# A change to a kernel

A Trainium2 kernel in raw Bass. Each change is traced through the code before it is run; then its result is given, and at the end why.

## The inputs

The reference program's inputs, by name, type and shape:

~~~text
x: float32 [2500, 256]
src: int32 [40000]
dst: int32 [40000]
edge_attr_64: float32 [40000, 64]
edge_type_8: int32 [40000]
edge_weight: float32 [40000]
L0_gnn_basis: float32 [4, 256, 256]
L0_gnn_comp: float32 [8, 4]
L0_gnn_loop_weight: float32 [256, 256]
L0_gnn_bias_param: float32 [256]
L0_ffn_router_w1: float32 [256, 128]
L0_ffn_router_b1: float32 [128]
L0_ffn_router_w2: float32 [128, 6]
L0_ffn_router_b2: float32 [6]
L0_ffn_expert_w1: float32 [6, 256, 256]
L0_ffn_expert_b1: float32 [6, 256]
L0_ffn_expert_w2: float32 [6, 256, 256]
L0_ffn_expert_b2: float32 [6, 256]
L0_ffn_expert_w3: float32 [6, 256, 256]
L0_ffn_expert_b3: float32 [6, 256]
L1_gnn_Wq: float32 [256, 256]
L1_gnn_bq: float32 [256]
L1_gnn_Wk: float32 [256, 256]
L1_gnn_bk: float32 [256]
L1_gnn_Wv: float32 [256, 256]
L1_gnn_bv: float32 [256]
L1_gnn_We: float32 [64, 32]
L1_gnn_be: float32 [32]
L1_gnn_Wo: float32 [256, 256]
L1_gnn_bo: float32 [256]
L1_gnn_ln1_g: float32 [256]
L1_gnn_ln1_b: float32 [256]
L1_gnn_ln2_g: float32 [256]
L1_gnn_ln2_b: float32 [256]
L1_gnn_W1: float32 [256, 1024]
L1_gnn_b1: float32 [1024]
L1_gnn_W2: float32 [1024, 256]
L1_gnn_b2: float32 [256]
L1_gnn_alpha: float32 [1]
L1_gnn_beta: float32 [1]
L1_ffn_router_w: float32 [8, 256]
L1_ffn_w1: float32 [8, 256, 256]
L1_ffn_b1: float32 [8, 256]
L1_ffn_w2: float32 [8, 256, 256]
L1_ffn_b2: float32 [8, 256]
~~~

## The kernel

This version passes the check below. Parts that the changes do not touch are left out, as marked.

~~~python
from contextlib import ExitStack
import concourse.bass as bass
from concourse import mybir
P = 128
N = 2500
NT = -(-N // P)
NP = NT * P
BT = 4
BLK = BT * P
NB = NP // BLK
D = 256
DK = D // P
E = 40000
G = 8
ET = -(-E // (P * G)) * G
EP = ET * P
W = 32
XS = NP // W
KS = ET + XS
ACCW = NP + W
# ... lines 21 to 23 left out
E0 = 6
E1 = 8
H = 8
DH = D // H
ED = 64
FF = 4 * D
FK = FF // P
# ... lines 31 to 36 stand in the diff
ALU = mybir.AluOpType
ACT = mybir.ActivationFunctionType
AX = mybir.AxisListType
COLS = {"rb1": 1, "eb1": 2 * E0, "eb2": 2 * E0, "ln1_g": 2, "ln1_b": 2, "ln2_g": 2, "ln2_b": 2,
        "bo": 2, "gb1": FK, "mb1": 2 * E1}
ROWS = {"bias0": D, "rb2": E0, "qkvb": 3 * D, "b2": D, "alpha": 1, "beta": 1, "comp": NREL * NBASE}
# ... lines 43 to 48 left out
COL, NCOL = places(COLS)
ROW, NROW = places(ROWS)
class Tally:
    def __init__(self, sem, i=0, per=0, base=0):
        self.sem, self.i, self.per, self.n, self.base = sem, i, per, 0, base
    def at(self, n):
        return self.i * self.per + (self.base + n)
    def mark(self, ins):
        ins.then_inc(self.sem, 1)
        self.n += 1
    def wait(self, eng):
        eng.wait_ge(self.sem, self.at(self.n))
    def close(self):
        assert self.n == self.per, (self.n, self.per)
def settle(eng):
    eng.nop(nofuse=True)
def ds(a, n):
# ... lines 66 to 87 stand in the diff
        lastS = m.sb("lastS", [P, ET])
        spanF = m.sb("spanF", [P, ET])
        spanI = m.sb("spanI", [P, ET], I32)
        moreI = m.sb("moreI", [P, ET], I32)
        more = m.sb("more", [P, ET])
        upto = m.sb("upto", [P, ET])
        past = m.sb("past", [P, ET])
        sel = m.sb("sel", [P, ET])
        pidx = m.sb("pidx", [P, 1])
        tidx = m.sb("tidx", [P, ET])
        xt = m.sb("xt", [P, 8])
        winx = m.sb("winx", [P, XS])
# ... lines 100 to 109 stand in the diff
        extra_turned = m.sem("extra_turned")
# ... lines 111 to 138 stand in the diff
                nc.gpsimd.iota(tidx[:, :], [[1, ET]], base=0, channel_multiplier=0, **kw)
                nc.gpsimd.iota(g.rev[:, :], [[-1, E1]], base=E1, channel_multiplier=0, **kw)
                nc.gpsimd.iota(g.tile[:, 0:ET], [[1, ET]], base=0, channel_multiplier=0)
                nc.gpsimd.memset(g.srcI[:, ET:KS + G], 0).then_inc(shapes_ready, 1)
# ... lines 143 to 161 stand in the diff
                    t.wait(dve)
                    for b in range(NBASE):
                        c = ROW["comp"][0] + r * NBASE + b
                        ins = nc.vector.scalar_tensor_tensor(out=g.coef[:, 0:ET, b], in0=hit[:, :], scalar=g.rows[:, c:c + 1],
                                                             in1=g.coef[:, 0:ET, b], op0=ALU.mult, op1=ALU.add)
# ... lines 167 to 209 left out
                nc.vector.tensor_copy(pickl[:, :], xt[:, 7:8].to_broadcast([P, P])).then_inc(extra_ready, 1)
# ... lines 211 to 216 left out
                over = dve.value_load(g.over[0:1, 0:1], min_val=0, max_val=2 * NP)
                with dve.If(over):
                    with dve.Fori(0, XS) as k:
                        tl = dve.value_load(g.tile[0:1, ds(k + ET, 1)], min_val=0, max_val=ET - 1)
                        nc.vector.tensor_tensor(g.dstrel[:, ds(k + ET, 1)], dstF[:, ds(tl, 1)], winx[:, ds(k, 1)], ALU.subtract)
                        nc.vector.tensor_copy(g.coef[:, ds(k + ET, 1), :], g.coef[:, ds(tl, 1), :])
                        nc.vector.tensor_copy(g.srcI[:, ds(k + ET, 1)], g.srcI[:, ds(tl, 1)]).then_inc(moved, 1)
                    dve.wait_ge(moved, XS)
            @block.tensor
            def _(pe):
                pe.wait_ge(picks_ready, 1)
                pe.wait_ge(dst_ready, 1)
                nc.tensor.matmul(psF[:, 0:ET], pick0[:, :], dstF[:, :], start=True, stop=True)
                nc.tensor.matmul(psL[:, 0:ET], pickl[:, :], dstF[:, :], start=True, stop=True).then_inc(ends_ready, 1)
                pe.wait_ge(extra_ready, 1)
                nc.tensor.matmul(psX[:, 0:P], pick0[:, :], g.ident[:, :], start=True, stop=True)
                nc.tensor.matmul(psX[:, P:2 * P], pickl[:, :], g.ident[:, :], start=True, stop=True).then_inc(extra_turned, 1)
# ... lines 234 to 241 left out
def norm_dve(nc, dve, g, nm, t, i, per, k, src, dst, done=None):
# ... lines 243 to 245 left out
        ins = nc.vector.bn_stats(nm.stat[:, q, :], src(q))
# ... lines 247 to 250 left out
        ins = nc.vector.bn_aggr(nm.mv[:, q, :], nm.stat[:, q, :])
# ... lines 252 to 256 left out
        ins = nc.vector.tensor_scalar(dst(q), src(q), nm.mv[:, q, 0:1], nm.rstd[:, q:q + 1], ALU.subtract, ALU.mult)
# ... lines 258 to 269 left out
def stage_self_loop(nc, d, g):
    with ExitStack() as ctx:
# ... lines 272 to 277 left out
        ch = m.sem("chain")
        xn_ready = m.sem("xn_ready")
        turned = m.sem("turned")
        xnT_ready = m.sem("xnT_ready")
        y_ready = m.sem("y_ready")
        stored = m.sem("stored")
# ... lines 284 to 300 left out
            def _(act):
                with act.Fori(0, NB) as i:
                    norm_act(nc, act, g, nm, i, 1, 0)
                    act.wait_ge(turned, i + 1)
                    nc.scalar.copy(xnT[:, :, :], psT[:, :, :]).then_inc(xnT_ready, 1)
            @block.tensor
            def _(pe):
                with pe.Fori(0, NB) as i:
                    pe.wait_ge(xn_ready, i + 1)
                    turn(nc, g, psT, lambda q: xn[:, q, :]).then_inc(turned, 1)
                    pe.wait_ge(xnT_ready, i + 1)
                    for q in range(BT):
                        for k in range(DK):
                            ins = nc.tensor.matmul(psY[:, q, :], xnT[:, k, q * P:(q + 1) * P], g.loopw[:, k, :],
                                                   start=(k == 0), stop=(k == DK - 1))
                    ins.then_inc(y_ready, 1)
            @block.sync
            def _(sp):
                with sp.Fori(0, NB) as i:
                    sp.wait_ge(xn_ready, i + 1)
                    sp.dma_start(d.xn[ds(i * BLK, BLK), :].rearrange("(t p) c -> p t c", p=P), xn[:, :, :]).then_inc(stored, 16)
                sp.wait_ge(stored, 16 * NB)
# ... lines 323 to 339 left out
def edge_loops(nc, eng, g, body):
    with eng.Fori(0, ET // G) as i:
        body(i)
    over = eng.value_load(g.over[0:1, 0:1], min_val=0, max_val=2 * NP)
# ... lines 344 to 346 left out
def stage_gather0(nc, d, g):
    with ExitStack() as ctx:
# ... lines 349 to 351 left out
        oh = m.sb("oh", [P, 2, 4, W])
# ... lines 353 to 360 left out
        cleared = m.sem("cleared")
        with nc.Block() as block:
            @block.scalar
            def _(act):
                first_indices(nc, g, ixs, copied)
                edge_loops(nc, act, g, lambda i: index_copies(nc, act, g, ixs, got, copied, i))
            @block.gpsimd
            def _(pool):
                edge_loops(nc, pool, g, lambda i: gathers(nc, pool, g, xg, ixs, d.xn, got, copied, z_ready, 1, i))
            @block.vector
            def _(dve):
# ... lines 372 to 385 left out
                def body(i):
                    for b in range(G):
                        w = dve.value_load(g.win[0:1, ds(i * G + b, 1)], min_val=0, max_val=NP)
                        dve.wait_ge(z_ready, i * G + (G + b + 1))
                        dve.wait_ge(z_added, i * G + (b + 4))
                        z = g.ZT[:, :, :, ds(w, W)]
                        nc.vector.tensor_tensor(z, psZ[:, b % 4, 0:DK * NBASE * W].rearrange("p (k b w) -> p k b w", k=DK, b=NBASE),
                                                z, ALU.add).then_inc(z_added, 1)
                        if b % 4 == 3:
                            build(i + 1, b // 4)
# ... lines 396 to 399 left out
            def _(pe):
                free_at_first(nc, g, psZ[0:32, 0, 0:32], z_ready, G)
                def body(i):
# ... lines 403 to 414 left out
def stage_bases(nc, d, g):
    with ExitStack() as ctx:
# ... lines 417 to 422 left out
        turned = m.sem("turned")
# ... lines 424 to 444 left out
            def _(act):
                with act.Fori(0, NB) as i:
                    for o in range(DK):
                        act.wait_ge(sums_ready, i * 2 + (o + 1))
                        act.wait_ge(turned, i + 1)
                        nc.scalar.copy(aT[:, o, :], psA[:, o, :]).then_inc(aT_ready, 1)
            @block.vector
            def _(dve):
                nc.vector.memset(g.spare[0:1, 2:3], 0.0).then_inc(added, 1)
                with dve.Fori(0, NB) as i:
                    dve.wait_ge(turned, i + 2)
                    xb = g.x[:, ds(i * BT, BT), :]
                    nc.vector.tensor_tensor(xb, psB[:, :, :], xb, ALU.add).then_inc(added, 1)
def gates_dve(nc, dve, g, r, t, i, n, psL, bias, last):
# ... lines 459 to 461 left out
    def spread(v):
# ... lines 463 to 490 left out
def mix_dve(nc, dve, r, t, n, g1, g2, done):
    def spread(v):
# ... lines 493 to 511 left out
def stage_experts0(nc, d, g):
# ... lines 513 to 515 left out
    with ExitStack() as ctx:
# ... lines 517 to 531 left out
        psC = m.ps("psC", [P, BT, D])
# ... lines 533 to 539 left out
        with nc.Block() as block:
            @block.vector
            def _(dve):
# ... lines 543 to 546 left out
                with dve.Fori(0, NB) as i:
# ... lines 548 to 577 left out
                    for q in range(BT):
                        dve.wait_ge(s.qkv_made, i * BT + (q + 1))
                        R = (psA if q % 2 == 0 else psB)[:, :, :].rearrange("p a c -> p (a c)")
# ... lines 581 to 587 left out
            def _(act):
                with act.Fori(0, NB) as i:
# ... lines 590 to 594 left out
                    for n, (what, e) in enumerate(order):
                        if what == "C":
                            continue
                        for o in range(DK):
                            src, ready, h, done, b = (psA, s.a_ready, h1, s.h1_ready, "eb1") if what == "A" else \
# ... lines 600 to 624 left out
            def _(pe):
                pe.wait_ge(g.weights0, 16 * 3 * E0)
                pe.wait_ge(g.qkv_loaded, 48)
                with pe.Fori(0, NB) as i:
# ... lines 629 to 635 left out
                    for what, e in order:
# ... lines 637 to 653 left out
                        if what == "C":
                            pe.wait_ge(s.h2_ready, i * (2 * E0) + (2 * e + 2))
                            for q in range(BT):
                                if q % 2 == 0:
                                    pe.wait_ge(s.c_used, i * (E0 * BT) + (e * BT + q + 2))
# ... lines 659 to 668 left out
                        if (what, e) == ("B", 1):
                            pe.wait_ge(s.gate_ready, i + 1)
                            pe.wait_ge(s.c_used, i * (E0 * BT) + BT)
# ... lines 672 to 682 left out
                    turn(nc, g, psW, lambda q: xn[:, q, :]).then_inc(s.turned, 1)
                    pe.wait_ge(s.xT_ready, i * 2 + 2)
                    for q in range(BT):
                        R = psA if q % 2 == 0 else psB
# ... lines 687 to 694 left out
            def _(sp):
                load_later(sp, d, g, s.stored)
                with sp.Fori(0, NB) as i:
                    sp.wait_ge(s.qkv_ready, i * BT + 2 * BT)
                    for j, table in ((1, d.k), (2, d.v)):
                        sp.dma_start(table[ds(i * BLK, BLK), :].rearrange("(t p) c -> p t c", p=P),
                                     qkv[:, :, j * D:(j + 1) * D]).then_inc(s.stored, 16)
                    sp.wait_ge(s.q3_ready, i + 1)
                    sp.dma_start(d.q3[ds(i * (3 * BLK), 3 * BLK), :].rearrange("(t p s) c -> p t s c", p=P, s=3),
                                 q3[:, :, :, :]).then_inc(s.stored, 16)
                sp.wait_ge(s.stored, 48 * NB + 16)
def load_later(sp, d, g, stored):
    for j, w in enumerate((d.wq, d.wk, d.wv)):
        sp.dma_start(g.wqkv[:, :, j * D:(j + 1) * D], w.rearrange("(k p) o -> p k o", p=P)).then_inc(g.qkv_loaded, 16)
    sp.dma_start(d.q3[3 * NP:3 * ACCW, :], g.none[0:3 * W, :]).then_inc(stored, 16)
    for dst, src in ((g.f1[:, :, :], d.f1.rearrange("(k p) o -> p k o", p=P)), (g.f2[:, :, :], d.f2.rearrange("(k p) o -> p k o", p=P)),
# ... lines 711 to 713 left out
        sp.dma_start(dst, src).then_inc(g.loaded1, 16)
N_LOADED1 = 8
def stage_scores(nc, d, g):
    with ExitStack() as ctx:
# ... lines 718 to 721 left out
        eft = m.sb("eft", [ED + 1, 2, 4 * P])
# ... lines 723 to 731 left out
        eft_got = [m.sem(f"eft_got{h}") for h in range(2)]
# ... lines 733 to 735 left out
        (s.copied, s.oh3_ready, s.turned, s.ohT_ready, s.ep_made, s.ep_ready, s.q_ready, s.with_ep, s.product,
         s.s_ready, s.ones) = (m.sem(n) for n in names)
        with nc.Block() as block:
            @block.scalar
            def _(act):
                first_indices(nc, g, ixs, s.copied)
                nc.scalar.copy(g.spare[0:1, 12:13], g.eps[0:1, 0:1]).then_inc(s.ohT_ready, 1)
                nc.scalar.copy(g.spare[0:1, 13:14], g.eps[0:1, 0:1]).then_inc(s.ep_ready, 1)
                def body(i):
                    index_copies(nc, act, g, ixs, got, s.copied, i)
                    for h in range(2):
                        act.wait_ge(s.turned, i * 2 + (h + 3))
                        act.wait_ge(s.q_ready, i * 2 + (h + 1))
                        nc.scalar.copy(ohT[:, h, :], psT[h][0:3 * W, 0:4 * P]).then_inc(s.ohT_ready, 1)
                        act.wait_ge(s.ep_made, i * 2 + (h + 3))
                        act.wait_ge(s.with_ep, i * 2 + (h + 1))
                        nc.scalar.copy(epb[:, h, :, :].rearrange("p t c -> p (t c)"), psE[:, 0:4 * DH]).then_inc(s.ep_ready, 1)
                edge_loops(nc, act, g, body)
            @block.gpsimd
            def _(pool):
# ... lines 756 to 781 stand in the diff
                nc.vector.memset(g.spare[0:1, 1:2], 0.0).then_inc(s.with_ep, 2)
                nc.vector.memset(g.spare[0:1, 2:3], 0.0).then_inc(s.product, 2)
                nc.vector.memset(g.spare[0:1, 3:4], 0.0).then_inc(s.s_ready, 1)
                def build(i, h):
                    dve.wait_ge(s.turned, i * 2 + (h + 1))
                    nc.vector.tensor_tensor(oh3[:, h, :, :], g.iota3[:, :].unsqueeze(1).to_broadcast([P, 4, 3 * W]),
                                            g.dstrel[:, ds(i * G + 4 * h, 4)].unsqueeze(2).to_broadcast([P, 4, 3 * W]),
                                            ALU.is_equal).then_inc(s.oh3_ready, 1)
                def body(i):
                    for h in range(2):
# ... lines 792 to 795 left out
                        nc.vector.tensor_tensor(prod[:, h, :, :].rearrange("p t (a c) -> p t a c", c=DH),
                                                kg[:, 4 * h:4 * h + 4, :].rearrange("p t (a c) -> p t a c", c=DH),
                                                epb[:, h, :, :].unsqueeze(2).to_broadcast([P, 4, H, DH]), ALU.add).then_inc(s.with_ep, 1)
                        dve.wait_ge(s.with_ep, i * 2 + (h + 3))
                        dve.wait_ge(s.q_ready, i * 2 + (h + 3))
                        nc.vector.tensor_tensor(prod[:, h, :, :], prod[:, h, :, :], psQ[:, 4 * h:4 * h + 4, :], ALU.mult).then_inc(s.product, 1)
                        dve.wait_ge(s.product, i * 2 + (h + 3))
                        nc.vector.tensor_reduce(g.S[:, ds(i * G + 4 * h, 4), :].rearrange("p t a -> p (t a)"),
                                                prod[:, h, :, :].rearrange("p t (a c) -> p (t a) c", c=DH), AX.X, ALU.add).then_inc(s.s_ready, 1)
# ... lines 805 to 810 left out
                over = dve.value_load(g.over[0:1, 0:1], min_val=0, max_val=2 * NP)
                with dve.If(over):
                    with dve.Fori(ET // G, KS // G) as i:
                        body(i)
                    dve.wait_ge(s.s_ready, 2 * KS // G + 1)
                    with dve.Fori(0, XS) as k:
                        tl = dve.value_load(g.tile[0:1, ds(k + ET, 1)], min_val=0, max_val=ET - 1)
                        Sd = g.S[:, ds(tl, 1), :]
                        nc.vector.tensor_tensor(Sd, Sd, g.S[:, ds(k + ET, 1), :], ALU.add).then_inc(s.s_ready, 1)
                        dve.wait_ge(s.s_ready, k + (2 * KS // G + 2))
# ... lines 821 to 824 left out
            def _(pe):
                pe.wait_ge(s.ones, 1)
# ... lines 827 to 830 left out
                def body(i):
                    for h in range(2):
# ... lines 833 to 836 left out
                        ins.then_inc(s.turned, 1)
                        pe.wait_ge(eft_got[h], i * 64 + 64)
# ... lines 839 to 851 left out
def stage_maximum(nc, d, g):
    NG = -(-ET // P)
    GT = [min(P, ET - P * j) for j in range(NG)]
    L = NG * H * P
    with ExitStack() as ctx:
        m = Mem(nc, ctx, "max")
        R = m.sb("R", [P, NG, H, P])
        M1 = m.sb("M1", [P, NG, H, P])
        flags = m.sb("flags", [P, L + 1])
# ... lines 861 to 863 left out
        same = m.sb("same", [H, ET])
# ... lines 865 to 869 left out
        ps = m.ps("ps", [P, 6, 512])
        psS = m.ps("psS", [P, 512])
        psR = m.ps("psR", [P, 512])
        ch, tn, pk, bk = m.sem("chain"), m.sem("turned"), m.sem("picked"), m.sem("back")
# ... lines 874 to 876 left out
        with nc.Block() as block:
            @block.tensor
            def _(pe):
# ... lines 880 to 889 left out
                for way in range(2):
                    pe.wait_ge(bk, 2 + 2 * way)
                    X, c = (M1, P - 1) if way == 0 else (M1, 0)
# ... lines 893 to 905 left out
            def _(dve):
                t = Tally(ch)
                T = [0]
                def turned(n=1):
# ... lines 910 to 934 left out
                for way in range(2):
# ... lines 936 to 962 left out
                    src = R[:, :, :, c]
# ... lines 964 to 976 left out
            def _(act):
                act.wait_ge(bk, 7)
                nc.scalar.activation(g.S[:, 0:ET, :], g.S[:, 0:ET, :], ACT.Exp)
def stage_gather1(nc, d, g):
    with ExitStack() as ctx:
# ... lines 982 to 984 left out
        oh = m.sb("oh", [P, 2, 4, W])
# ... lines 986 to 990 left out
        (s.copied, s.oh_ready, s.pv_ready, s.o_ready, s.o_added, s.cleared, s.moved) = (m.sem(n) for n in names)
        with nc.Block() as block:
            @block.scalar
            def _(act):
                first_indices(nc, g, ixs, s.copied)
                edge_loops(nc, act, g, lambda i: index_copies(nc, act, g, ixs, got, s.copied, i))
            @block.gpsimd
            def _(pool):
                edge_loops(nc, pool, g, lambda i: gathers(nc, pool, g, vg, ixs, d.v, got, s.copied, s.pv_ready, 4, i))
            @block.vector
            def _(dve):
# ... lines 1002 to 1005 left out
                over = dve.value_load(g.over[0:1, 0:1], min_val=0, max_val=2 * NP)
                with dve.If(over):
                    with dve.Fori(0, XS) as k:
                        tl = dve.value_load(g.tile[0:1, ds(k + ET, 1)], min_val=0, max_val=ET - 1)
# ... lines 1010 to 1016 left out
                def body(i):
# ... lines 1018 to 1039 left out
            def _(pe):
                free_at_first(nc, g, psO[0:32, 3, 0:32], s.o_ready, 2)
                def body(i):
                    for h in range(2):
                        pe.wait_ge(s.oh_ready, i * 2 + (h + 1))
                        pe.wait_ge(s.pv_ready, i * 2 + (h + 3))
                        pe.wait_ge(s.o_added, i * G + (4 * h + 1))
                        for j in range(4):
                            for c in range(3):
                                ins = nc.tensor.matmul(psO[0:VG, h, (j * 3 + c) * W:(j * 3 + c + 1) * W], pv[:, h, j, c * VG:(c + 1) * VG],
                                                       oh[:, h, j, :], start=True, stop=True)
                        ins.then_inc(s.o_ready, 1)
# ... lines 1052 to 1074 left out
            def _(pool):
                nc.gpsimd.memset(head[:, :, :], 1.0).then_inc(s.head_ready, 1)
                pool.wait_ge(s.head_ready, 1)
                first = DH * (D - 2 * VG)
                nc.gpsimd.affine_select(out=head[:, :, :], in_=head[:, :, :], compare_op=ALU.is_ge, fill=0.0, base=first,
                                        pattern=[[VG, 3], [1, VG]], channel_multiplier=-DH).then_inc(s.head_ready, 1)
                pool.wait_ge(s.head_ready, 2)
                nc.gpsimd.affine_select(out=head[:, :, :], in_=head[:, :, :], compare_op=ALU.is_ge, fill=0.0, base=DH - 1 - first,
                                        pattern=[[-VG, 3], [-1, VG]], channel_multiplier=DH).then_inc(s.head_ready, 1)
            @block.sync
            def _(sp):
                for w_sb, w in ((g.mw1, d.mw1), (g.mw2, d.mw2)):
                    for e in range(E1):
                        sp.dma_start(w_sb[:, e, :, :], w[e].rearrange("(k p) o -> p k o", p=P)).then_inc(g.weights1, 16)
# ... lines 1089 to 1171 left out
def stage_experts1(nc, d, g):
# ... lines 1173 to 1175 left out
    with ExitStack() as ctx:
# ... lines 1177 to 1182 left out
        spare = m.sb("spare", [1, DH])
# ... lines 1184 to 1186 left out
        psC = m.ps("psC", [P, BT, D])
# ... lines 1188 to 1192 left out
        with nc.Block() as block:
            @block.vector
            def _(dve):
# ... lines 1196 to 1198 left out
                with dve.Fori(0, NB) as i:
# ... lines 1200 to 1216 left out
                    dve.wait_ge(s.stored, i * 16 + 16)
                    nc.vector.tensor_tensor(acc[:, :, :], psW[:, :, :].rearrange("p a c -> p (a c)").rearrange("p (t c) -> p t c", t=BT),
                                            xn[:, :, :], ALU.add).then_inc(s.acc_ready, 1)
                    dve.wait_ge(s.acc_ready, i + 2)
                    for e in range(E1):
                        for q in range(BT):
# ... lines 1223 to 1225 left out
                            nc.vector.scalar_tensor_tensor(out=acc[:, q, :], in0=psC[:, q, :], scalar=r.gate[:, q, e:e + 1],
                                                           in1=acc[:, q, :], op0=ALU.mult, op1=ALU.add).then_inc(s.c_used, 1)
                    dve.wait_ge(s.c_used, i * (E1 * BT) + (E1 * BT + BT))
                    nc.vector.tensor_tensor(acc[:, :, :], acc[:, :, :], g.x[:, ds(i * BT, BT), :], ALU.add).then_inc(s.out_ready, 1)
                    t.close()
            @block.scalar
            def _(act):
                with act.Fori(0, NB) as i:
                    norm_act(nc, act, g, nm, i, 1, 0)
                    act.wait_ge(s.turned, i + 1)
# ... lines 1236 to 1238 left out
                    for e in range(E1):
# ... lines 1240 to 1243 left out
                        if e == 1:
                            act.wait_ge(s.gate_turned, i + 1)
                            nc.scalar.copy(r.gateT[:, :], psC[0:E1, 0:2, :].rearrange("p a c -> p (a c)")).then_inc(s.gateT_ready, 1)
            @block.tensor
            def _(pe):
                pe.wait_ge(g.weights1, 16 * 2 * E1)
                with pe.Fori(0, NB) as i:
                    pe.wait_ge(s.acc_ready, i + 1)
                    pe.wait_ge(s.xn_ready, i + 1)
                    turn(nc, g, psW, lambda q: xn[:, q, :]).then_inc(s.turned, 1)
# ... lines 1254 to 1290 left out
            def _(sp):
                sp.dma_start(spare[:, :], d.be).then_inc(s.stored, 16)
                with sp.Fori(0, NB) as i:
                    sp.wait_ge(s.out_ready, i + 1)
                    sp.dma_start(d.out[ds(i * BLK, BLK), :].rearrange("(t p) c -> p t c", p=P), acc[:, :, :]).then_inc(s.stored, 16)
                sp.wait_ge(s.stored, 16 * NB + 16)
class Names:
# ... lines 1298 to 1304 stand in the diff
    "wo": ([D, D], F32), "f1": ([D, FF], F32), "f2": ([FF, D], F32), "rt": ([D, E1], F32),
    "mw1": ([E1, D, D], F32), "mw2": ([E1, D, D], F32), "mb2": ([E1, D], F32),
# ... lines 1307 to 1318 stand in the diff
        g.identb = m.sb("identb", [P, P], BF16)
        g.iota = m.sb("iota", [P, W])
        g.iota3 = m.sb("iota3", [P, 3 * W])
        g.rev = m.sb("rev", [P, E1])
        g.eps = m.sb("eps", [P, 1])
        g.spare = m.sb("spare", [1, 16])
        g.none = m.sb("none", [P, D], BF16)
        g.cols = m.sb("cols", [P, NCOL])
        g.rows = m.sb("rows", [P, NROW])
        g.x = m.sb("x", [P, NT, D])
        g.srcI = m.sb("srcI", [P, KS + G], I32)
        g.ew = m.sb("ew", [P, ET])
        g.dstF = m.sb("dstF", [P, ET])
        g.dstrel = m.sb("dstrel", [P, KS + G])
# ... lines 1333 to 1338 stand in the diff
        g.b3 = m.sb("b3", [E0, D])
        g.experts = m.sb("experts", [P, 3 * E0, DK, D])
        g.w1, g.w2, g.w3 = (g.experts[:, j * E0:(j + 1) * E0, :, :] for j in range(3))
        g.mw1, g.mw2 = (g.experts[:, j * E1:(j + 1) * E1, :, :] for j in range(2))
        with ExitStack() as sums:
            ms = Mem(nc, sums, "z0")
# ... lines 1345 to 1350 stand in the diff
            if stages >= 2:
                stage_gather0(nc, d, g)
                stage_bases(nc, d, g)
        if stages < 3:
            debug_out(nc, d, g, stages)
# ... lines 1356 to 1388 left out
def debug_out(nc, d, g, stages, what=None, tiles=NT):
    with ExitStack() as ctx:
        s = ctx.enter_context(nc.semaphore("dbg"))
        with nc.Block() as block:
            @block.sync
            def _(sp):
                sp.dma_start(d.out[0:tiles * P, :].rearrange("(t p) c -> p t c", p=P), (g.x if what is None else what)[:, 0:tiles, :]).then_inc(s, 16)
                sp.wait_ge(s, 16)
                sp.wait_ge(g.weights0, 16 * 3 * E0)
                if stages >= 3:
                    sp.wait_ge(g.loaded1, 16 * N_LOADED1)
                if stages == 5:
                    sp.wait_ge(g.weights1, 16 * 2 * E1)
def edge_columns(a, pad):
    import numpy as np
    return np.ascontiguousarray(np.concatenate([a, np.full(EP - E, pad, a.dtype)]).reshape(ET, P).T)
def layout(i):
    import numpy as np
    def cat(names, shape):
        return np.concatenate([np.asarray(i[n]).reshape(shape) for n in names], axis=1)
    x = np.asarray(i["x"])
    out = {
        "x": np.concatenate([x, np.zeros((NP - N, D), x.dtype)]),
        "src": edge_columns(np.asarray(i["src"]), 0), "dst": edge_columns(np.asarray(i["dst"]), N),
# ... lines 1413 to 1419 stand in the diff
    out["cols"] = np.ascontiguousarray(np.concatenate([np.asarray(i[col[n]]).reshape(-1, P) for n in COLS]).T)
    row = {"bias0": ["L0_gnn_bias_param"], "rb2": ["L0_ffn_router_b2"], "qkvb": ["L1_gnn_bq", "L1_gnn_bk", "L1_gnn_bv"],
           "b2": ["L1_gnn_b2"], "alpha": ["L1_gnn_alpha"], "beta": ["L1_gnn_beta"], "comp": ["L0_gnn_comp"]}
    out["rows"] = np.concatenate([cat(row[n], (1, -1)) for n in ROWS], axis=1)
    for name, source in {"basis": "L0_gnn_basis", "loopw": "L0_gnn_loop_weight", "rw1": "L0_ffn_router_w1", "rw2": "L0_ffn_router_w2",
                         "w1": "L0_ffn_expert_w1", "w2": "L0_ffn_expert_w2", "w3": "L0_ffn_expert_w3", "b3": "L0_ffn_expert_b3",
                         "wq": "L1_gnn_Wq", "wk": "L1_gnn_Wk", "wv": "L1_gnn_Wv", "we": "L1_gnn_We", "wo": "L1_gnn_Wo",
                         "f1": "L1_gnn_W1", "f2": "L1_gnn_W2", "mw1": "L1_ffn_w1", "mw2": "L1_ffn_w2", "mb2": "L1_ffn_b2"}.items():
        out[name] = np.asarray(i[source])
    out["be"] = np.asarray(i["L1_gnn_be"]).reshape(1, DH)
# ... lines 1430 to 1438 left out
~~~

## The check

Each version is built for the chip and then run in the instruction-level simulator with its race detector on. The run must end, and the outputs must be finite and agree with the reference within bounds. A version can fail by a data race, a semaphore race, a deadlock, NaN or inf, wrong values, a read of memory that it has not written, or a refusal by the build. The simulator fills memory that was never written with NaN and refuses most reads of bytes that still belong to an earlier tile.

## Change 1, to the kernel above

~~~diff
--- before.py
+++ after.py
@@ -31,6 +31,7 @@
 EPS = 1e-5
 VG = 88
 BIG = 3.0e38
+LINE = EP // P
 F32 = mybir.dt.float32
 BF16 = mybir.dt.bfloat16
 I32 = mybir.dt.int32
@@ -66,22 +67,223 @@
     return bass.ds(a, n)
 class Mem:
     def __init__(self, nc, ctx, prefix):
-        self.nc, self.ctx, self.prefix = nc, ctx, prefix
+        self.nc, self.ctx, self.prefix, self.cleared = nc, ctx, prefix, []
     def sb(self, name, shape, dt=F32):
         return self.ctx.enter_context(self.nc.sbuf_tensor(f"{self.prefix}_{name}", list(shape), dt))
     def ps(self, name, shape, dt=F32):
         return self.ctx.enter_context(self.nc.psum_tensor(f"{self.prefix}_{name}", list(shape), dt))
+    def cleared_sem(self, name):
+        self.cleared.append(self.nc.alloc_semaphore(name=f"{self.prefix}_{name}"))
+        return self.cleared[-1]
+    def clear(self):
+        self.nc.clear_and_free_semaphores(self.cleared)
     def sem(self, name):
         return self.ctx.enter_context(self.nc.semaphore(f"{self.prefix}_{name}"))
+def stage_load(nc, d, g):
+    with ExitStack() as ctx:
+        m = Mem(nc, ctx, "load")
+        ahead = m.sb("ahead", [P, LINE + 1], I32)
+        down = m.sb("down", [P, LINE])
+        downs = m.sb("downs", [P, 1])
+        ones = m.sb("ones", [P, 1])
+        count = m.sb("count", [1, 1])
+        diag = m.sb("diag", [P, P])
+        psC = m.ps("psC", [P, 512])
+        loaded, line_loaded, chain = m.cleared_sem("loaded"), m.cleared_sem("line_loaded"), m.cleared_sem("chain")
+        diag_ready, downs_ready, counted = m.cleared_sem("diag_ready"), m.cleared_sem("downs_ready"), m.cleared_sem("counted")
+        with nc.Block() as block:
+            @block.sync
+            def _(sp):
+                sp.dma_start(ahead[:, :], d.line).then_inc(line_loaded, 16)
+                for dst, src in ((g.dstI[:, :], d.dst), (g.typI[:, :], d.typ), (g.srcI[:, 0:ET], d.src),
+                                 (g.ew[:, :], d.ew), (g.cols[:, :], d.cols),
+                                 (g.rows[:, :], d.rows.to_broadcast([P, NROW]))):
+                    sp.dma_start(dst, src).then_inc(loaded, 16)
+                for b in range(NB):
+                    sp.dma_start(g.x[:, b * BT:(b + 1) * BT, :],
+                                 d.x[b * BLK:(b + 1) * BLK, :].rearrange("(t p) c -> p t c", p=P)).then_inc(loaded, 16)
+                sp.dma_start(g.basis[:, :, :, :], d.basis.rearrange("b (k p) o -> p b k o", p=P)).then_inc(loaded, 16)
+                sp.dma_start(g.loopw[:, :, :], d.loopw.rearrange("(k p) o -> p k o", p=P)).then_inc(loaded, 16)
+                sp.dma_start(g.rw1[:, :, :], d.rw1.rearrange("(k p) o -> p k o", p=P)).then_inc(loaded, 16)
+                sp.dma_start(g.rw2[:, :], d.rw2).then_inc(loaded, 16)
+                sp.dma_start(g.b3[:, :], d.b3).then_inc(loaded, 16)
+                for w_sb, w in ((g.w1, d.w1), (g.w2, d.w2), (g.w3, d.w3)):
+                    for e in range(E0):
+                        sp.dma_start(w_sb[:, e, :, :], w[e].rearrange("(k p) o -> p k o", p=P)).then_inc(g.weights0, 16)
+                sp.wait_ge(line_loaded, 16)
+                sp.wait_ge(loaded, 16 * (6 + NB + 5))
+            @block.gpsimd
+            def _(pool):
+                nc.gpsimd.iota(diag[:, :], [[-1, P]], base=0, channel_multiplier=1,
+                               allow_small_or_imprecise_dtypes=True).then_inc(diag_ready, 1)
+            @block.vector
+            def _(dve):
+                t = Tally(chain)
+                nc.vector.memset(ones[:, :], 1.0)
+                nc.vector.memset(g.eps[:, :], EPS)
+                dve.wait_ge(diag_ready, 1)
+                nc.vector.tensor_scalar(g.ident[:, :], diag[:, :], 0.0, None, ALU.is_equal)
+                nc.vector.tensor_scalar(g.identb[:, :], diag[:, :], 0.0, None, ALU.is_equal)
+                dve.wait_ge(line_loaded, 16)
+                t.mark(nc.vector.tensor_tensor(down[:, :], ahead[:, 0:LINE], ahead[:, 1:LINE + 1], ALU.is_gt))
+                t.wait(dve)
+                nc.vector.tensor_reduce(downs[:, :], down[:, :], AX.X, ALU.add).then_inc(downs_ready, 1)
+                dve.wait_ge(counted, 1)
+                t.mark(nc.vector.tensor_copy(count[:, :], psC[0:1, 0:1]))
+                t.wait(dve)
+                nc.vector.tensor_scalar(g.flags[:, 0:1], count[:, :], 0.0, None, ALU.is_gt)
+                nc.vector.tensor_scalar(g.flags[:, 1:2], count[:, :], 0.0, None, ALU.is_equal)
+            @block.tensor
+            def _(pe):
+                pe.wait_ge(downs_ready, 1)
+                nc.tensor.matmul(psC[0:1, 0:1], downs[:, :], ones[:, :], start=True, stop=True).then_inc(counted, 1)
+        m.clear()
+def stage_sort(nc, d, g):
+    RN = 512
+    with ExitStack() as ctx:
+        m = Mem(nc, ctx, "sort")
+        nodes = m.sb("nodes", [P, NP])
+        oh = m.sb("oh", [P, NP], BF16)
+        junk = m.sb("junk", [P, NP])
+        base = m.sb("base", [P, NP])
+        hist = m.sb("hist", [P, NP])
+        onesb = m.sb("onesb", [P, P], BF16)
+        below = m.sb("below", [P, P])
+        same = m.sb("same", [P, P])
+        wide = m.sb("wide", [P, P])
+        dstF = m.sb("dstF", [P, ET])
+        col = m.sb("col", [P, 1])
+        part = m.sb("part", [P, 3])
+        rank = m.sb("rank", [P, ET])
+        place = m.sb("place", [P, 1], I32)
+        rec = m.sb("rec", [P, 4 + P])
+        efT = m.sb("efT", [ED, P])
+        psR = m.ps("psR", [P, NP])
+        psD = m.ps("psD", [P, 512])
+        shapes_ready, chain, zeroed = m.cleared_sem("shapes_ready"), m.cleared_sem("chain"), m.cleared_sem("zeroed")
+        wide_ready, spread, seen, counted = m.cleared_sem("wide_ready"), m.cleared_sem("spread"), m.cleared_sem("seen"), m.cleared_sem("counted")
+        ef_got, rec_ready, scattered = m.cleared_sem("ef_got"), m.cleared_sem("rec_ready"), m.cleared_sem("scattered")
+        chain2, chain3, back, turned, efT_ready, stored = (m.cleared_sem(n) for n in
+                                                           ("chain2", "chain3", "back", "turned", "efT_ready", "stored"))
+        with nc.Block() as block:
+            @block.gpsimd
+            def _(pool):
+                with pool.If(pool.value_load(g.flags[0:1, 0:1], min_val=0, max_val=1)):
+                    kw = dict(allow_small_or_imprecise_dtypes=True)
+                    nc.gpsimd.iota(nodes[:, :], [[1, NP]], base=0, channel_multiplier=0, **kw)
+                    nc.gpsimd.iota(below[:, :], [[-1, P]], base=0, channel_multiplier=1, **kw).then_inc(shapes_ready, 1)
+                    with pool.Fori(0, ET) as t:
+                        pool.wait_ge(rec_ready, t + 1)
+                        settle(pool)
+                        nc.gpsimd.indirect_dma_start(d.sorted[:, :], bass.IndirectOffsetOnAxis(ap=place[:, 0:1], axis=0),
+                                                     rec[:, 0:4 + ED], None).then_inc(scattered, 16)
+                    pool.wait_ge(scattered, 16 * ET)
+            @block.sync
+            def _(sp):
+                with sp.If(sp.value_load(g.flags[0:1, 0:1], min_val=0, max_val=1)):
+                    sp.wait_ge(zeroed, 1)
+                    sp.dma_start(rec[:, 4:4 + ED], d.ef[0:P, :]).then_inc(ef_got, 16)
+                    with sp.Fori(1, ET) as t:
+                        sp.wait_ge(scattered, t * 16)
+                        settle(sp)
+                        sp.dma_start(rec[:, 4:4 + ED], d.ef[ds(t * P, P), :]).then_inc(ef_got, 16)
+                    sp.wait_ge(ef_got, 16 * ET)
+                    sp.wait_ge(scattered, 16 * ET)
+                    with sp.Fori(0, ET) as t:
+                        sp.wait_ge(chain3, t + 1)
+                        settle(sp)
+                        sp.dma_start(rec[:, 0:4 + ED], d.sorted[ds(t * P, P), :]).then_inc(back, 16)
+                        sp.wait_ge(efT_ready, t + 1)
+                        settle(sp)
+                        sp.dma_start(d.efs[:, ds(t * P, P)], efT[:, :]).then_inc(stored, 16)
+                    sp.wait_ge(back, 16 * ET)
+                    sp.wait_ge(stored, 16 * ET)
+            @block.vector
+            def _(dve):
+                with dve.If(dve.value_load(g.flags[0:1, 0:1], min_val=0, max_val=1)):
+                    nc.vector.memset(onesb[:, :], 1.0)
+                    nc.vector.memset(rec[:, :], 0.0).then_inc(zeroed, 1)
+                    nc.vector.memset(hist[:, :], 0.0)
+                    nc.vector.memset(g.spare[0:1, 0:1], 0.0).then_inc(chain, 1)
+                    dve.wait_ge(shapes_ready, 1)
+                    nc.vector.tensor_scalar(junk[:, 0:P], below[:, :], 0.0, None, ALU.is_gt).then_inc(zeroed, 1)
+                    dve.wait_ge(zeroed, 2)
+                    nc.vector.tensor_copy(below[:, :], junk[:, 0:P])
+                    nc.vector.tensor_copy(dstF[:, :], g.dstI[:, :]).then_inc(zeroed, 1)
+                    dve.wait_ge(zeroed, 3)
+                    with dve.Fori(0, ET) as i:
+                        t = Tally(chain, i, 5, 1)
+                        t.wait(dve)
+                        t.mark(nc.vector.tensor_copy(col[:, :], dstF[:, ds(i, 1)]))
+                        t.wait(dve)
+                        nc.vector.tensor_copy(wide[:, :], col[:, :].to_broadcast([P, P])).then_inc(wide_ready, 1)
+                        t.mark(nc.vector.tensor_scalar(oh[:, :], nodes[:, :], col[:, 0:1], None, ALU.is_equal))
+                        t.wait(dve)
+                        nc.vector.scalar_tensor_tensor(out=junk[:, :], in0=nodes[:, :], scalar=col[:, 0:1], in1=hist[:, :],
+                                                       op0=ALU.is_equal, op1=ALU.mult, accum_out=part[:, 0:1]).then_inc(seen, 1)
+                        dve.wait_ge(spread, i + 1)
+                        t.mark(nc.vector.scalar_tensor_tensor(out=same[:, :], in0=psD[:, 0:P], scalar=col[:, 0:1], in1=below[:, :],
+                                                              op0=ALU.is_equal, op1=ALU.mult, accum_out=part[:, 1:2]))
+                        t.wait(dve)
+                        dve.wait_ge(seen, i + 1)
+                        t.mark(nc.vector.tensor_tensor(rank[:, ds(i, 1)], part[:, 0:1], part[:, 1:2], ALU.add))
+                        dve.wait_ge(counted, i + 1)
+                        t.mark(nc.vector.tensor_tensor(hist[:, :], hist[:, :], psR[:, :], ALU.add))
+                        t.close()
+                    dve.wait_ge(chain, 5 * ET + 1)
+                    t = Tally(chain2)
+                    t.mark(nc.vector.memset(base[:, :], 0.0))
+                    t.wait(dve)
+                    t.mark(nc.vector.tensor_tensor_scan(junk[:, :], hist[:, :], base[:, :], 0.0, ALU.add, ALU.add))
+                    t.wait(dve)
+                    t.mark(nc.vector.tensor_tensor(base[:, :], junk[:, :], hist[:, :], ALU.subtract))
+                    with dve.Fori(0, ET) as i:
+                        t = Tally(chain2, i, 3, 3)
+                        t.wait(dve)
+                        t.mark(nc.vector.tensor_copy(col[:, :], dstF[:, ds(i, 1)]))
+                        t.wait(dve)
+                        t.mark(nc.vector.scalar_tensor_tensor(out=junk[:, :], in0=nodes[:, :], scalar=col[:, 0:1], in1=base[:, :],
+                                                              op0=ALU.is_equal, op1=ALU.mult, accum_out=part[:, 0:1]))
+                        t.wait(dve)
+                        dve.wait_ge(ef_got, i * 16 + 16)
+                        nc.vector.tensor_tensor(place[:, :], part[:, 0:1], rank[:, ds(i, 1)], ALU.add)
+                        for c, from_ in enumerate((g.srcI, g.dstI, g.typI, g.ew)):
+                            ins = nc.vector.tensor_copy(rec[:, c:c + 1], from_[:, ds(i, 1)])
+                        ins.then_inc(rec_ready, 1)
+                        dve.wait_ge(rec_ready, i + 1)
+                        t.mark(nc.vector.tensor_copy(g.spare[0:1, 5:6], g.eps[0:1, 0:1]))
+                        t.close()
+                    nc.vector.memset(g.spare[0:1, 1:2], 0.0).then_inc(chain3, 1)
+                    with dve.Fori(0, ET) as i:
+                        dve.wait_ge(back, i * 16 + 16)
+                        for c, to in enumerate((g.srcI, g.dstI, g.typI, g.ew)):
+                            nc.vector.tensor_copy(to[:, ds(i, 1)], rec[:, c:c + 1])
+                        dve.wait_ge(turned, i + 1)
+                        nc.vector.tensor_copy(efT[:, :], psD[0:ED, 0:P]).then_inc(efT_ready, 1)
+                        dve.wait_ge(stored, i * 16 + 16)
+                        nc.vector.memset(g.spare[0:1, 2:3], 0.0).then_inc(chain3, 1)
+            @block.tensor
+            def _(pe):
+                with pe.If(pe.value_load(g.flags[0:1, 0:1], min_val=0, max_val=1)):
+                    pe.wait_ge(zeroed, 1)
+                    with pe.Fori(0, ET) as i:
+                        pe.wait_ge(wide_ready, i + 1)
+                        nc.tensor.matmul(psD[:, 0:P], wide[:, :], g.ident[:, :], start=True, stop=True).then_inc(spread, 1)
+                        pe.wait_ge(seen, i + 1)
+                        for j in range(NP // RN):
+                            ins = nc.tensor.matmul(psR[:, j * RN:(j + 1) * RN], onesb[:, :], oh[:, j * RN:(j + 1) * RN],
+                                                   start=True, stop=True)
+                        ins.then_inc(counted, 1)
+                    with pe.Fori(0, ET) as i:
+                        pe.wait_ge(back, i * 16 + 16)
+                        nc.tensor.transpose(psD[:, 0:P], rec[:, 4:4 + P], g.ident[:, :]).then_inc(turned, 1)
+        m.clear()
 def stage_tables(nc, d, g):
     with ExitStack() as ctx:
         m = Mem(nc, ctx, "tab")
-        dstI = m.sb("dstI", [P, ET], I32)
-        typI = m.sb("typI", [P, ET], I32)
         dstF = g.dstF
         typF = m.sb("typF", [P, ET])
         hit = m.sb("hit", [P, ET])
-        diag = m.sb("diag", [P, P])
         pick0 = m.sb("pick0", [P, P])
         pickl = m.sb("pickl", [P, P])
         firstS = m.sb("firstS", [P, ET])
@@ -100,10 +302,8 @@
         psF = m.ps("psF", [P, 512])
         psL = m.ps("psL", [P, 512])
         psX = m.ps("psX", [P, 512])
-        loaded = m.sem("loaded")
         shapes_ready = m.sem("shapes_ready")
         ch = m.sem("chain")
-        ident_ready = m.sem("ident_ready")
         picks_ready = m.sem("picks_ready")
         ends_ready = m.sem("ends_ready")
         extra_ready = m.sem("extra_ready")
@@ -111,28 +311,9 @@
         dst_ready = m.sem("dst_ready")
         moved = m.sem("moved")
         with nc.Block() as block:
-            @block.sync
-            def _(sp):
-                for dst, src in ((dstI[:, :], d.dst), (typI[:, :], d.typ), (g.srcI[:, 0:ET], d.src),
-                                 (g.ew[:, :], d.ew), (g.cols[:, :], d.cols),
-                                 (g.rows[:, :], d.rows.to_broadcast([P, NROW]))):
-                    sp.dma_start(dst, src).then_inc(loaded, 16)
-                for b in range(NB):
-                    sp.dma_start(g.x[:, b * BT:(b + 1) * BT, :],
-                                 d.x[b * BLK:(b + 1) * BLK, :].rearrange("(t p) c -> p t c", p=P)).then_inc(loaded, 16)
-                sp.dma_start(g.basis[:, :, :, :], d.basis.rearrange("b (k p) o -> p b k o", p=P)).then_inc(loaded, 16)
-                sp.dma_start(g.loopw[:, :, :], d.loopw.rearrange("(k p) o -> p k o", p=P)).then_inc(loaded, 16)
-                sp.dma_start(g.rw1[:, :, :], d.rw1.rearrange("(k p) o -> p k o", p=P)).then_inc(loaded, 16)
-                sp.dma_start(g.rw2[:, :], d.rw2).then_inc(loaded, 16)
-                sp.dma_start(g.b3[:, :], d.b3).then_inc(loaded, 16)
-                for w_sb, w in ((g.w1, d.w1), (g.w2, d.w2), (g.w3, d.w3)):
-                    for e in range(E0):
-                        sp.dma_start(w_sb[:, e, :, :], w[e].rearrange("(k p) o -> p k o", p=P)).then_inc(g.weights0, 16)
-                sp.wait_ge(loaded, 16 * (6 + NB + 5))
             @block.gpsimd
             def _(pool):
                 kw = dict(allow_small_or_imprecise_dtypes=True)
-                nc.gpsimd.iota(diag[:, :], [[-1, P]], base=0, channel_multiplier=1, **kw)
                 nc.gpsimd.iota(g.iota[:, :], [[1, W]], base=0, channel_multiplier=0, **kw)
                 nc.gpsimd.iota(g.iota3[:, :], [[1, W], [0, 3]], base=0, channel_multiplier=0, **kw)
                 nc.gpsimd.iota(pidx[:, :], [[0, 1]], base=0, channel_multiplier=1, **kw)
@@ -143,19 +324,14 @@
             @block.vector
             def _(dve):
                 t = Tally(ch)
-                nc.vector.memset(g.eps[:, :], EPS)
                 nc.vector.memset(g.none[:, :], 0.0)
                 nc.vector.memset(g.coef[:, :, :], 0.0)
                 t.mark(nc.vector.memset(g.dstrel[:, ET:KS + G], -1.0))
                 dve.wait_ge(shapes_ready, 1)
-                nc.vector.tensor_scalar(g.ident[:, :], diag[:, :], 0.0, None, ALU.is_equal)
-                nc.vector.tensor_scalar(g.identb[:, :], diag[:, :], 0.0, None, ALU.is_equal).then_inc(ident_ready, 1)
-                dve.wait_ge(ident_ready, 1)
                 nc.vector.tensor_copy(pick0[:, :], g.ident[:, 0:1].to_broadcast([P, P]))
                 nc.vector.tensor_copy(pickl[:, :], g.ident[:, P - 1:P].to_broadcast([P, P])).then_inc(picks_ready, 1)
-                dve.wait_ge(loaded, 16 * (6 + NB + 5))
-                nc.vector.tensor_copy(dstF[:, :], dstI[:, :]).then_inc(dst_ready, 1)
-                t.mark(nc.vector.tensor_copy(typF[:, :], typI[:, :]))
+                nc.vector.tensor_copy(dstF[:, :], g.dstI[:, :]).then_inc(dst_ready, 1)
+                t.mark(nc.vector.tensor_copy(typF[:, :], g.typI[:, :]))
                 t.wait(dve)
                 for r in range(NREL):
                     t.mark(nc.vector.tensor_scalar(hit[:, :], typF[:, :], float(r), None, ALU.is_equal))
@@ -756,26 +932,31 @@
                 edge_loops(nc, pool, g, lambda i: gathers(nc, pool, g, kg, ixs, d.k, got, s.copied, s.with_ep, 4, i))
             @block.sync
             def _(sp):
-                def body(i, extra):
+                def body(i, extra, features):
                     for h in range(2):
                         sp.wait_ge(s.ep_made, i * 2 + (h + 1))
                         if not extra:
-                            sp.dma_start(eft[0:ED, h, :], d.eft[:, ds((i * G + 4 * h) * P, 4 * P)]).then_inc(eft_got[h], 64)
+                            sp.dma_start(eft[0:ED, h, :], features[:, ds((i * G + 4 * h) * P, 4 * P)]).then_inc(eft_got[h], 64)
                         for j in range(4):
                             b = 4 * h + j
                             if extra:
                                 tl = sp.value_load(g.tile[0:1, ds(i * G + b, 1)], min_val=0, max_val=ET - 1)
-                                sp.dma_start(eft[0:ED, h, j * P:(j + 1) * P], d.eft[:, ds(tl * P, P)]).then_inc(eft_got[h], 16)
+                                sp.dma_start(eft[0:ED, h, j * P:(j + 1) * P], features[:, ds(tl * P, P)]).then_inc(eft_got[h], 16)
                             w = sp.value_load(g.win[0:1, ds(i * G + b, 1)], min_val=0, max_val=NP)
                             if j == 0:
                                 sp.wait_ge(s.q_ready, i * 2 + (h + 1))
                             sp.dma_start(qw[:, b, :], d.q3[ds(w * 3, 3 * W), :]).then_inc(qw_got[b], 16)
-                with sp.Fori(0, ET // G) as i:
-                    body(i, False)
-                over = sp.value_load(g.over[0:1, 0:1], min_val=0, max_val=2 * NP)
-                with sp.If(over):
-                    with sp.Fori(ET // G, KS // G) as i:
-                        body(i, True)
+                def steps(features):
+                    with sp.Fori(0, ET // G) as i:
+                        body(i, False, features)
+                    over = sp.value_load(g.over[0:1, 0:1], min_val=0, max_val=2 * NP)
+                    with sp.If(over):
+                        with sp.Fori(ET // G, KS // G) as i:
+                            body(i, True, features)
+                with sp.If(sp.value_load(g.flags[0:1, 1:2], min_val=0, max_val=1)):
+                    steps(d.eft)
+                with sp.If(sp.value_load(g.flags[0:1, 0:1], min_val=0, max_val=1)):
+                    steps(d.efs)
             @block.vector
             def _(dve):
                 nc.vector.memset(eft[ED:ED + 1, :, :], 1.0).then_inc(s.ones, 1)
@@ -1298,7 +1479,7 @@
     pass
 IN = {
     "x": ([NP, D], F32), "src": ([P, ET], I32), "dst": ([P, ET], I32), "typ": ([P, ET], I32), "ew": ([P, ET], F32),
-    "eft": ([ED, EP], F32), "cols": ([P, NCOL], F32), "rows": ([1, NROW], F32),
+    "line": ([P, LINE + 1], I32), "ef": ([EP, ED], F32), "eft": ([ED, EP], F32), "cols": ([P, NCOL], F32), "rows": ([1, NROW], F32),
     "basis": ([NBASE, D, D], F32), "loopw": ([D, D], F32), "rw1": ([D, RH], F32), "rw2": ([RH, E0], F32),
     "w1": ([E0, D, D], F32), "w2": ([E0, D, D], F32), "w3": ([E0, D, D], F32), "b3": ([E0, D], F32),
     "wq": ([D, D], F32), "wk": ([D, D], F32), "wv": ([D, D], F32), "we": ([ED, DH], F32), "be": ([1, DH], F32),
@@ -1307,12 +1488,14 @@
 }
 def program(nc, stages=99):
     d, g = Names(), Names()
-    (d.x, d.src, d.dst, d.typ, d.ew, d.eft, d.cols, d.rows, d.basis, d.loopw, d.rw1, d.rw2, d.w1, d.w2, d.w3, d.b3,
+    (d.x, d.src, d.dst, d.typ, d.ew, d.line, d.ef, d.eft, d.cols, d.rows, d.basis, d.loopw, d.rw1, d.rw2, d.w1, d.w2, d.w3, d.b3,
      d.wq, d.wk, d.wv, d.we, d.be, d.wo, d.f1, d.f2, d.rt, d.mw1, d.mw2, d.mb2) = \
         (nc.dram_tensor(f"in_{name}", shape, dt, kind="ExternalInput").ap() for name, (shape, dt) in IN.items())
     d.out = nc.dram_tensor("out_0", [NP, D], F32, kind="ExternalOutput").ap()
     d.xn, d.k, d.v = (nc.dram_tensor(f"table_{name}", [NP, D], F32).ap() for name in ("xn", "k", "v"))
     d.q3 = nc.dram_tensor("table_q3", [3 * ACCW, D], BF16).ap()
+    d.sorted = nc.dram_tensor("sorted_edges", [EP, 4 + ED], F32).ap()
+    d.efs = nc.dram_tensor("sorted_features", [ED, EP], F32).ap()
     with ExitStack() as ctx:
         m = Mem(nc, ctx, "g")
         g.ident = m.sb("ident", [P, P])
@@ -1333,6 +1516,7 @@
         g.win = m.sb("win", [1, KS], I32)
         g.tile = m.sb("tile", [1, KS], I32)
         g.over = m.sb("over", [1, 1], I32)
+        g.flags = m.sb("flags", [1, 2], I32)
         g.weights0 = m.sem("weights0")
         g.rw1 = m.sb("rw1", [P, DK, RH])
         g.rw2 = m.sb("rw2", [P, E0])
@@ -1345,6 +1529,10 @@
             g.coef = ms.sb("coef", [P, KS + G, NBASE])
             g.basis = ms.sb("basis", [P, NBASE, DK, D])
             g.loopw = ms.sb("loopw", [P, DK, D])
+            g.dstI = ms.sb("dstI", [P, ET], I32)
+            g.typI = ms.sb("typI", [P, ET], I32)
+            stage_load(nc, d, g)
+            stage_sort(nc, d, g)
             stage_tables(nc, d, g)
             stage_self_loop(nc, d, g)
             g.ZT = ms.sb("ZT", [P, DK, NBASE, ACCW])
@@ -1413,7 +1601,11 @@
         "typ": edge_columns(np.asarray(i["edge_type_8"]), 0), "ew": edge_columns(np.asarray(i["edge_weight"]), 0),
     }
     ef = np.asarray(i["edge_attr_64"])
-    out["eft"] = np.ascontiguousarray(np.concatenate([ef, np.zeros((EP - E, ED), ef.dtype)]).T)
+    out["ef"] = np.concatenate([ef, np.zeros((EP - E, ED), ef.dtype)])
+    out["eft"] = np.ascontiguousarray(out["ef"].T)
+    dst = np.asarray(i["dst"])
+    line = np.concatenate([dst, np.full(EP + 1 - E, N, dst.dtype)])
+    out["line"] = np.ascontiguousarray(np.concatenate([line[:EP].reshape(P, LINE), line[LINE:][::LINE].reshape(P, 1)], axis=1))
     col = {"rb1": "L0_ffn_router_b1", "eb1": "L0_ffn_expert_b1", "eb2": "L0_ffn_expert_b2", "ln1_g": "L1_gnn_ln1_g",
            "ln1_b": "L1_gnn_ln1_b", "ln2_g": "L1_gnn_ln2_g", "ln2_b": "L1_gnn_ln2_b", "bo": "L1_gnn_bo",
            "gb1": "L1_gnn_b1", "mb1": "L1_ffn_b1"}
~~~

### Trace

1. Hunks in order.
 - `LINE = EP // P`.
 - `Mem` gains `cleared_sem` and `clear`.
 - New `stage_load`: `ahead`, `down`, `downs`, `ones`, `count`, `diag`, `psC`, six semaphores, and all the loads that were in `stage_tables`.
 - New `stage_sort`: about 51 KB per partition, `psR`, `psD`, and sixteen cleared semaphores.
 - `stage_tables` loses its sync block, `dstI`, `typI`, `diag`, `loaded` and `ident_ready`.
 - `stage_scores` picks `d.eft` or `d.efs` by flag.
 - `program` gains `line`, `ef`, `sorted`, `efs`, `g.flags`, `g.dstI`, `g.typI`. `layout` gains `ef` and `line`.

2. Sizes. NT = 20 and NP = 2560. ET = 40·8 = 320, EP = 40960, LINE = 320. The host array `line` has 40000 + 961 = 40961 entries. `line[:EP].reshape(128, 320)` is legal. `line[320:][::320]` takes indices 320, 640, ..., 40960, which is 128 values. The concatenation is [128, 321], as `"line": ([P, LINE + 1], I32)` says. Row p's last column is the next row's first entry, and row 127 gets N = 2500.

3. Are the inputs bound to the right names? `IN` has ew, line, ef, eft, cols. The tuple has `d.ew, d.line, d.ef, d.eft, d.cols`. The orders agree.

4. `stage_load`, vector stream. `ones` and `eps` are memset. After `diag_ready` reaches 1, `ident` and `identb` are made from `diag`, which the pool iota fills. After `line_loaded` reaches 16, `down` is written with chain 1. `t.wait` waits for 1, then `downs` is reduced and `downs_ready` becomes 1. Two threads wait on `line_loaded`, and only one DMA raises it, to exactly 16, so no partial count can meet the wait.

5. Tensor stream: after `downs_ready` the matmul has K = 128 and one output element, fp32 in PSUM, with `start=True`. Does it see `ones`? That memset is an earlier vector instruction than the one raising `downs_ready`. The vector queue is strict FIFO, and the Trainium skill's page "VectorE: DVE Perf Modes" describes a pipeline flush between ops but warns that it is no visibility fence for an immediate same-engine reader. Here the reader is another engine, behind an engine-attached increment of an instruction that comes six instructions later and after a chain wait. The memset has long landed.

6. The vector stream then waits `counted` 1, copies `psC[0:1, 0:1]` to `count` with chain 2, waits for 2, and writes both flags. `g.flags` is int32 in SBUF, so the narrow PSUM write rule does not enter. One PSUM input is allowed. Sync waits `loaded` 16·(6+5+5) = 256: six table DMAs, NB = 5 x blocks, and basis, loopw, rw1, rw2, b3. That is 16 DMAs, so the count matches.

7. What does the count give? If destinations are in order, every `is_gt` is 0, including the tail of 2500s. `count` = 0, `flags[0]` = 0, `flags[1]` = 1. The earlier kernel picks the first and last destination of each tile and opens W = 32 windows with XS = 80 spare tiles. That suits sorted destinations, so the check's data is most likely sorted and the sort is skipped at run time.

8. The sort must still build. `psR` is 10240 B = 5 banks, `psD` is 1 bank, 6 of 8. Each `RN = 512` matmul fills one bank, with `oh` and `onesb` both bf16. The scatter is issued from gpsimd, where indirect DMA is allowed, and nothing on gpsimd touches PSUM. `scalar_tensor_tensor` takes `psD` as its only PSUM tensor. All SBUF operands of vector ops start at partition 0. `psD[0:ED, 0:P]` to `efT` is [64, 128] both ways.

9. If it were taken, would it hang? Trip 0: chain starts at 1, and the `Tally` base 1 waits 1. `col` makes 2, `oh` 3, `same` 4, `rank` 5, `hist` 6, so 5 per trip and `t.close()` holds. The tensor loop waits `wide_ready` 1, raises `spread` 1, waits `seen` 1, raises `counted` 1. Trip 160 starts at 801. After trip 319 the chain is 1601 = `5 * ET + 1`.
 The second loop starts at chain2 = 3. `col`, `junk` and the spare copy add 3 per trip. `ef_got` 16 comes from the load before the loop. Pool waits `rec_ready` 1 and raises `scattered` 16, then sync loads the next features. `place` is rewritten only after `ef_got` 32, which follows `scattered` 16, so no overwrite occurs under a running scatter.
 Third loop: chain3 = 1, back 16, turned 1, efT_ready 1, stored 16, chain3 = 2. It is closed. The transpose reads `rec[:, 4:132]`; columns 68 on are zero from `memset(rec[:, :], 0.0)`.

10. `stage_tables` without its waits. The removed `dve.wait_ge(loaded, ...)` covered `dstI`, `typI`, `g.rows`. Sync now completes that wait inside the earlier Block. Cross-stage reads throughout the kernel (gathers of `d.xn` after sync waits `stored`) already rest on Block ends joining the engines. `ident_ready` covered `ident` before `pick0`; it is now made two Blocks earlier. The tensor side reads `ident` after `extra_ready`. `shapes_ready` still gets its one increment from the srcI memset, and no remaining printed line names the removed `diag`.

11. In-flight weight loads: 18 DMAs raise `g.weights0`, a persistent semaphore, into persistent `g.experts`. Freed `load_` buffers are not their targets, and `clear` names only its own list.

12. Is `m.clear()` ordered? It runs after each Block, so earlier waits and increments are behind the Block's end. Load's semaphores may be reissued in sort, where the skipped branches touch none. Sort's may be reissued to tables, where the vector engine soon raises `ch` and `picks_ready`. If the clear is one engine's instruction with nothing joining the engines after it, those increments are unordered with it, which would be a semaphore race. Neither the printed lines nor the Trainium skill say what `clear_and_free_semaphores` emits or in which order freed numbers return. This remains the open risk.

13. `stage_scores`: with `flags[1]` = 1 `steps(d.eft)` runs exactly the old loops, 40 trips; then `flags[0]` = 0 skips the second. The sums of `eft_got[h]` (64 per trip) and `qw_got` are unchanged. Exactly one of the two flags is 1, so no doubled increments appear.

14. Space: `dstI` and `typI` add 2560 B while `ZT` lives. The total cannot be formed from the printed lines. The sort's 51 KB is freed before `ZT` (over 80 KB if NBASE is 4) is allocated.

15. Weighing. The data path closes: line layout, flags, counts and branch choice. The riskiest new accesses in memory are tables' reads of `g.dstI`, closed by `sp.wait_ge(loaded, 16 * (6 + NB + 5))` and the Block end. The main doubt is the semaphore clear between Blocks, resting on builder behaviour not printed; a space refusal is a smaller one. A pass is forecast, with a semaphore race as the strongest alternative.

Verdict before the run: it passes the check (chance of passing: 60 in 100).

### Result

The version failed with a semaphore race.

~~~text
SemaphoreRace: DVE (I-452) increments semaphore 102:tab_chain from 0 to 1 but is not ordered after Pool (I-437), which cleared it: on hardware the increment may land before that and be discarded.
~~~

## Trying a fix

Step 12 names this fault. `clear()` emits Pool's I-437 after the Block of `stage_load` or `stage_sort`; DVE's I-452 raises 102:tab_chain from 0 to 1 unordered with it. Every engine must join after each clear, so `Mem.clear` is the one place, serving both stages.

~~~diff
--- before.py
+++ after.py
@@ -78,4 +78,7 @@
     def clear(self):
         self.nc.clear_and_free_semaphores(self.cleared)
+        with self.nc.Block() as block:
+            for body in (block.gpsimd, block.vector, block.scalar, block.tensor, block.sync):
+                body(settle)
     def sem(self, name):
         return self.ctx.enter_context(self.nc.semaphore(f"{self.prefix}_{name}"))
~~~

The short Block follows the clear in program order and has a body on all five engines, so its end should join DVE behind Pool's clear before `stage_tables` starts, and likewise between load and sort. It adds no named semaphore and no memory. The risks are that a Block end joins less than the stages assume, that a bare nop body is refused, or that the race hid another fault. Chance of passing: 80 in 100.

The patched version passed the check.

The run confirms that the race is gone with both Blocks added; neither was tested alone, and the patched version was not run on a chip. The patch cures the fault and keeps the whole change. It gives up any overlap of engines across the two clears. "Every engine must join after each clear" is too wide: sync has no body in the Block of `stage_tables`, and that Block's end would hold it back, if a Block's end also joins an engine without a body, which no printed line shows. No other printed clear needs mending.

## Why change 1 failed

The deciding rule comes from the message: an increment not ordered after the clear may land first and be discarded. The Block's end before the clear orders nothing behind it, and `dve.wait_ge(shapes_ready, 1)` comes only after the first mark.

The failing version was not run on a chip, where it could hang: with that increment lost, the chain reaches 1 after the `typF` copy, while `t.wait(dve)` asks for 2. Before the change no printed clear stood before `stage_tables`.

The trace in hindsight. Step 12 found the place and described the fault for `ch`, then left it as an "open risk", and step 15 forecast a pass. Its inclusion of `picks_ready` was wrong: that increment stands behind `dve.wait_ge(shapes_ready, 1)`, and Pool raises `shapes_ready` after its clear. A clear has to be executed by some engine, so the question was what orders the other four behind it. For the vector engine's first mark no printed line of the failing version does: it waits on nothing in `stage_tables` before the `g.dstrel` mark.

Step 9 called the taken sort branch closed by its counts alone. It did not ask about load's clear: `nc.vector.memset(rec[:, :], 0.0).then_inc(zeroed, 1)` also increments with no wait on Pool after the flag load, so a reissued number could race there too. That path is most likely not run here, and the patched version has a Block after load's clear for it.

Step 5 miscounted: the instruction that raises `downs_ready` comes five vector instructions after the `ones` memset, not six. Its conclusion stands.

To carry over. When a change clears and frees semaphores between stages, find for every engine what orders its first increment of a possibly reissued number after the clear. A Block that ends before the clear does not.
